# A change to a kernel

A Trainium2 kernel in raw Bass. Each change is traced through the code before it is run; then its result is given, and at the end why.

## The inputs

From the reference program:

~~~python
kernel_name = 'mk_adj_preln_d1_adj_r2_6f37b6'
_drawn_inputs = setup_inputs
def setup_inputs(seed: int=0):
    np.random.seed(seed)
    _w = jnp.asarray
    def _rec_inputs():
        import jax
        import jax.numpy as jnp
        _gk = jax.random.key(seed)
        x = -0.0005207 + 1.001 * jax.random.normal(jax.random.fold_in(_gk, 1), (4096, 128), jnp.float32)
        _a = jax.random.bernoulli(jax.random.fold_in(_gk, 2), 0.000976562, (4096, 4096))
        _a = jnp.logical_or(_a, jnp.swapaxes(_a, -1, -2))
        _a = jnp.logical_or(_a, jnp.eye(4096, dtype=bool))
        _af = _a.astype(jnp.float32)
        _af = _af * jax.random.uniform(jax.random.fold_in(_gk, 3), (4096, 4096), jnp.float32, 0.05, 1)
        adj = _af
        return (x, adj)
    x, adj = _rec_inputs()
    def _L0_gnn_setup():
        import jax, jax.numpy as jnp
        import numpy as np
        D_IN = 128
        D_ATTN = 64
        STEPS = 2
        TOP_P = 0.9
        TAU = 1.0
        LN_EPS = 1e-05
        N_NODES = 4096
        def _top_p_attention(X, W1, W2, W3):
            q = X @ W1.T @ W2.T
            k = X @ W3.T
            logits = q @ k.T / TAU
            probs = jax.nn.softmax(logits, axis=-1)
            idx = jnp.argsort(-probs, axis=-1)
            sp = jnp.take_along_axis(probs, idx, axis=-1)
            cs = jnp.cumsum(sp, axis=-1)
            keep_sorted = cs - sp < TOP_P
            rows = jnp.arange(probs.shape[0])[:, None]
            mask = jnp.zeros(probs.shape, dtype=bool).at[rows, idx].set(keep_sorted)
            A = probs * mask
            return A / jnp.maximum(A.sum(-1, keepdims=True), 1e-12)
        key = jax.random.key(seed)
        ks = jax.random.split(key, 8)
        N, d, da, steps = (N_NODES, D_IN, D_ATTN, STEPS)
        X = jax.random.normal(ks[0], (N, d), dtype=jnp.float32)
        S = jax.random.uniform(ks[1], (N, N), dtype=jnp.float32)
        W1 = jax.random.normal(ks[2], (da, d), dtype=jnp.float32) / np.sqrt(d)
        W2 = jax.random.normal(ks[3], (da, da), dtype=jnp.float32) / np.sqrt(da)
        W3 = jax.random.normal(ks[4], (da, d), dtype=jnp.float32) / np.sqrt(d)
        U1 = jax.random.normal(ks[5], (steps, d, d), dtype=jnp.float32) / np.sqrt(d)
        U2 = jax.random.normal(ks[6], (steps, d, d), dtype=jnp.float32) / np.sqrt(d)
        ln_g = jnp.ones((d,), dtype=jnp.float32)
        ln_b = jnp.zeros((d,), dtype=jnp.float32)
        return {'X': X, 'S': S, 'W1': W1, 'W2': W2, 'W3': W3, 'U1': U1, 'U2': U2, 'ln_g': ln_g, 'ln_b': ln_b}
    _L0_gnn_all = _L0_gnn_setup()
    _L0_gnn_in = {k: v for k, v in _L0_gnn_all.items() if k in ('W1', 'W2', 'W3', 'U1', 'U2', 'ln_g', 'ln_b')}
    del _L0_gnn_all
    return {'x': x, 'adj': adj, 'L0_gnn_W1': _L0_gnn_in['W1'], 'L0_gnn_W2': _L0_gnn_in['W2'], 'L0_gnn_W3': _L0_gnn_in['W3'], 'L0_gnn_U1': _L0_gnn_in['U1'], 'L0_gnn_U2': _L0_gnn_in['U2'], 'L0_gnn_ln_g': _L0_gnn_in['ln_g'], 'L0_gnn_ln_b': _L0_gnn_in['ln_b']}
def setup_inputs(seed=0):
    import zlib
    import numpy as np
    out = dict(_drawn_inputs(seed))
    spreads = {'L0_gnn_ln_g': (1.0, 0.2), 'L0_gnn_ln_b': (0.0, 0.1)}
    factors = {}
    for name, (base, spread) in spreads.items():
        noise = np.random.default_rng([zlib.crc32(name.encode()), seed]).standard_normal(out[name].shape)
        drawn = base * np.exp(spread * noise) if base else spread * noise
        out[name] = jnp.asarray(drawn.astype(out[name].dtype))
    for name, factor in factors.items():
        out[name] = (out[name] * factor).astype(out[name].dtype)
    return out
~~~

## The kernel

This version passes the check below. Parts that the changes do not touch are left out, as marked.

~~~python
import concourse.bass as bass
from concourse import mybir
from contextlib import ExitStack
def top_p_graph_mix(nc, x, adj_t, w1_t, w2_tt, w3_tt, u_t, gain, shift, ident_d, out, xf_rows):
    f32, f16, bf16, i32 = mybir.dt.float32, mybir.dt.float16, mybir.dt.bfloat16, mybir.dt.int32
    ALU, ACT, AX = mybir.AluOpType, mybir.ActivationFunctionType, mybir.AxisListType
    P = 128
    N, D = x.shape
    T = N // P
    PAIRS = T // 2
    GROUPS = T // 4
    STEPS = 2
    DE = D + 2
    CH = 1024
    NCH = N // CH
    SJ = 4
    NSC = T // 2 // SJ
    SEG = 256
    NSEG = N // SEG
    ROUNDS = 6
    NTOP = 8 * ROUNDS
    KQ = 10.0
    SHIFT = 13.0
    QS = 256.0
    LS = 1.0 / (QS * QS)
    TAIL = 0.1
    Z10 = 1.2815516
    B10 = 1.7549833
    LN_EPS = 1e-5
    EPS_COLLAPSE = 1.0 + 2.0 ** -22
    with ExitStack() as ctx:
        def sb(name, shape, dt=f32):
            return ctx.enter_context(nc.sbuf_tensor(name, shape, dt))
        def sem(name):
            return ctx.enter_context(nc.semaphore(name))
        e = [[sb(f"e{k}{v}", [P, N]) for v in range(2)] for k in range(2)]
        pm = [sb(f"pm{v}", [P, N]) for v in range(2)]
        hE = sb("hE", [P, T * DE])
        xaE = sb("xaE", [P, T * DE])
        xf = sb("xf", [P, T * D])
        q16 = sb("q16", [P, N], f16)
        k_hi = sb("k_hi", [P, N], f16)
        k_lo = sb("k_lo", [P, N], f16)
        junk = sb("junk", [P, N], bf16)
        s_ring = [sb(f"s_ring{i}", [P, SJ * 512]) for i in range(2)]
        pt = [sb(f"pt{i}", [P, 512]) for i in range(2)]
        out_t = sb("out_t", [P, 512])
        q1s = out_t[0:64, :]
        ident = sb("ident", [P, P])
        ones = sb("ones", [P, NTOP])
# ... lines 51 to 58 left out
        ks = sb("ks", [P, 1])
        ks16 = sb("ks16", [P, 1], f16)
        st32 = sb("st32", [P, 4 * T])
        mx = sb("mx", [P, 2 * NCH])
        cand = sb("cand", [P, 2 * NSEG * 8])
        top = sb("top", [P, 2 * NTOP])
        pre = sb("pre", [P, 2 * NTOP])
        wn = sb("wn", [P, 2 * NTOP])
        sm = sb("sm", [P, 64])
        flag = sb("flag", [P, 32])
        flag_t = sb("flag_t", [P, 32])
        flag_i = sb("flag_i", [P, 2], i32)
        cst = sb("cst", [P, 8])
        stat = [{n: sb(f"{n}{k}", [P, 2]) for n in
                 ("negm", "mu", "z", "lnr", "f", "g0", "g1", "g2", "nt", "hi", "q", "d",
                  "t0", "t1", "t2", "pw", "l0", "l1", "lo", "a", "b", "c")} for k in range(2)]
        lg = [ctx.enter_context(nc.psum_tensor(f"lg{i}", [P, CH], f32)) for i in range(2)]
        aux = [ctx.enter_context(nc.psum_tensor(f"aux{i}", [P, 512], f32)) for i in range(2)]
        sacc = ctx.enter_context(nc.psum_tensor("sacc", [P, 512], f32))
        pv = ctx.enter_context(nc.psum_tensor("pv", [P, 512], f32))
        RS = 264
        ld_x, ld_w = sem("ld_x"), sem("ld_w")
        consts = sem("consts")
        ln_a, ln_b, ln_c, ln_d = sem("ln_centred"), sem("ln_squares"), sem("ln_var"), sem("ln_rstd")
        h_ready = sem("h_ready")
        su_xt, su_xts, su_q1, su_q1s = sem("su_xt"), sem("su_xts"), sem("su_q1"), sem("su_q1s")
        su_qk, su_split, su_ks, su_mu, su_done = (sem("su_qk"), sem("su_split"), sem("su_ks"),
                                                  sem("su_mu"), sem("su_done"))
        s_loaded = [sem(f"s_loaded{i}") for i in range(2)]
        s_used = [sem(f"s_used{i}") for i in range(2)]
        l_ready, l_evac, neg_ready = sem("l_ready"), sem("l_evac"), sem("neg_ready")
        act_step, pool_t = sem("act_step"), sem("pool_t")
        masked, aux_ready, pt_ready, pt_used = sem("masked"), sem("aux_ready"), sem("pt_ready"), sem("pt_used")
        pv_read = sem("pv_read")
        s_evac, st_ready, s_scaled = sem("s_evac"), sem("st_ready"), sem("s_scaled")
        zf_stored = sem("zf_stored")
        ld_f, fin_tr, fin_ts, fin_z, fin_h, fin_out, stored, fin_free = (sem("ld_f"), sem("fin_tr"), sem("fin_ts"),
                                                               sem("fin_z"), sem("fin_h"), sem("fin_out"), sem("stored"), sem("fin_free"))
        def row_tile(buf, t, w=D):
            return buf[:, bass.ds(t * DE, w)]
# ... lines 99 to 105 left out
        FT = [pm[0][:, 512 * a:512 * (a + 1)] for a in range(4)]
        gsb, bsb = pm[1][:, 0:D], pm[1][:, D:2 * D]
        us = [pm[1][:, D * (2 + a):D * (3 + a)] for a in range(4)]
        def by_tile(buf, n=T, w=D):
            return buf.rearrange("p (t d) -> p t d", d=w)
        block = ctx.enter_context(nc.Block())
        @block.sync
        def _(sp):
# ... lines 114 to 116 left out
            for s in range(STEPS):
                def blocks(g, first=False):
                    for c in range(2 * NSC):
                        i = c % 2
                        if not (first and c < 2):
                            sp.wait_ge(s_used[i], (s * GROUPS + g) * NSC + c // 2)
                        sp.dma_start(s_ring[i][:], adj_t[bass.ds(g, 1), c].rearrange("g p n -> (g p) n")
                                     ).then_inc(s_loaded[i], 16)
                blocks(0, s == 0)
                with sp.Fori(1, GROUPS) as g:
                    blocks(g)
            sp.wait_ge(fin_h, 1)
            sp.wait_ge(zf_stored, 16 * GROUPS)
            sp.dma_start(by_tile(x_fin[:]), x.rearrange("(t p) d -> p t d", p=P)).then_inc(ld_f, 16)
            sp.dma_start(fin_src[:].rearrange("p (g n) -> p g n", n=4 * D), xf_rows.rearrange("g p n -> p g n")).then_inc(ld_f, 16)
            for a in range(4):
                sp.dma_start(us[a], u_t[a]).then_inc(ld_f, 16)
            sp.dma_start(gsb, gain).then_inc(ld_f, 16)
            sp.dma_start(bsb, shift).then_inc(ld_f, 16)
            sp.wait_ge(fin_out, 1)
            sp.dma_start(out.rearrange("(t p) d -> p t d", p=P), by_tile(h2[:])).then_inc(stored, 16)
            sp.wait_ge(stored, 16)
        @block.gpsimd
        def _(pool):
            def op(ins):
                pool.drain()
            g_ = nc.gpsimd
            tt, ts = g_.tensor_tensor, g_.tensor_scalar
            for c, val in enumerate((0.5, 2.718281828459045, -1.0, -0.5)):
                g_.memset(cst[:, 2 * c:2 * c + 2], val)
            pool.drain()
            HALF, EULER, NEG1, NEGH = (cst[:, 2 * c:2 * c + 2] for c in range(4))
            def rstd(n):
                pool.wait_ge(ln_c, n + 1)
                v = st32[:, 2 * T:3 * T]
                op(ts(v, v, 1.0 / D, LN_EPS, ALU.mult, ALU.add))
                tt(v, v, NEGH[:, 0:1].broadcast_to([P, T]), ALU.pow).then_inc(ln_d, 1)
            def pair(s, pr, k):
                gp = s * PAIRS + pr
                m = {n: t_[:] for n, t_ in stat[k].items()}
                z, d, t0, t1, t2, q, a, b, c = (m[n] for n in ("z", "d", "t0", "t1", "t2", "q", "a", "b", "c"))
                def clip(o, src, lo, hi):
                    for v in range(2):
                        c_ = slice(v, v + 1)
                        ts(o[:, c_], src[:, c_], lo[:, c_], hi if isinstance(hi, float) else hi[:, c_], ALU.max, ALU.min)
                    pool.drain()
                pool.wait_ge(act_step, 4 * gp + 1)
                op(tt(a, m["lnr"], m["mu"], ALU.subtract))
                op(ts(a, a, 2.0, 1e-6, ALU.mult, ALU.max))
                op(tt(b, a, HALF, ALU.pow))
                op(ts(m["pw"], b, 1.0 / B10, None, ALU.mult))
                op(tt(a, a, m["mu"], ALU.add))
                op(ts(b, b, -Z10, None, ALU.mult))
                op(tt(a, a, b, ALU.add))
                op(tt(t0, EULER, a, ALU.pow))
                op(ts(d, z, TAIL, None, ALU.mult))
                op(ts(m["lo"], d, 1.01 / N, None, ALU.mult))
                clip(t0, t0, m["lo"], 0.98)
                ts(m["nt"], t0, -1.0, None, ALU.mult).then_inc(pool_t, 1)
                pool.wait_ge(act_step, 4 * gp + 2)
                op(tt(b, d, NEG1, ALU.pow))
                op(ts(a, m["g0"], 0.5, N / 2, ALU.mult, ALU.add))
                op(tt(a, a, t0, ALU.mult))
                op(tt(a, a, m["f"], ALU.add))
                op(tt(m["l0"], z, a, ALU.subtract))
                op(tt(b, b, m["l0"], ALU.mult))
                op(ts(b, b, 1e-6, None, ALU.max))
                op(ts(c, m["pw"], -1.0, None, ALU.mult))
                op(tt(c, b, c, ALU.pow))
                op(ts(c, c, 0.25, 4.0, ALU.max, ALU.min))
                op(tt(t1, t0, c, ALU.mult))
                clip(t1, t1, m["lo"], 0.98)
                ts(m["nt"], t1, -1.0, None, ALU.mult).then_inc(pool_t, 1)
                op(tt(a, m["l0"], NEG1, ALU.pow))
                op(tt(a, a, t0, ALU.mult))
                op(tt(a, a, t0, ALU.mult))
                op(tt(a, a, m["pw"], ALU.mult))
                op(ts(q, a, KQ, 2.0, ALU.mult, ALU.min))
                def secant(ta, tb, tc, la, lb, ga, gb):
                    op(tt(a, ga, gb, ALU.subtract))
                    op(ts(a, a, 0.5, None, ALU.mult))
                    op(tt(b, ta, tb, ALU.add))
                    op(tt(b, b, a, ALU.mult))
                    op(ts(b, b, 0.5, None, ALU.mult))
                    op(tt(lb, la, b, ALU.add))
                    op(tt(b, tb, ta, ALU.subtract))
                    op(tt(a, a, b, ALU.mult))
                    op(tt(b, b, b, ALU.mult))
                    op(ts(c, q, KQ, None, ALU.mult))
                    op(tt(a, a, c, ALU.add))
                    op(tt(c, q, q, ALU.mult))
                    op(tt(b, b, c, ALU.add))
                    op(tt(a, a, NEG1, ALU.pow))
                    op(tt(a, a, b, ALU.mult))
                    op(ts(q, a, KQ, None, ALU.mult))
                    op(tt(c, tb, NEG1, ALU.pow))
                    op(tt(a, a, c, ALU.mult))
                    op(tt(b, d, lb, ALU.subtract))
                    op(tt(a, a, b, ALU.mult))
                    op(tt(tc, tb, a, ALU.add))
                    op(ts(a, tb, 0.6, None, ALU.mult))
                    op(ts(b, tb, 1.6, None, ALU.mult))
                    clip(tc, tc, a, b)
                    clip(tc, tc, m["lo"], 0.98)
                pool.wait_ge(act_step, 4 * gp + 3)
                secant(t0, t1, t2, m["l0"], m["l1"], m["g0"], m["g1"])
                ts(m["nt"], t2, -1.0, None, ALU.mult).then_inc(pool_t, 1)
                pool.wait_ge(act_step, 4 * gp + 4)
                secant(t1, t2, t0, m["l1"], m["l0"], m["g1"], m["g2"])
                op(ts(a, q, SHIFT / KQ, None, ALU.mult))
                op(tt(a, a, t0, ALU.add))
                op(ts(b, m["g2"], 40.0 - N, 2.0, ALU.is_le, ALU.mult))
                for v in range(2):
                    last = ts(m["hi"][:, v:v + 1], a[:, v:v + 1], b[:, v:v + 1], None, ALU.max)
                last.then_inc(pool_t, 1)
            rstd(0)
            for s in range(STEPS):
                def group(g):
                    for u in range(2):
                        pair(s, 2 * g + u, u)
                def store(g):
                    pool.wait_ge(s_scaled, GROUPS + g + 1)
                    pool.dma_start(xf_rows[bass.ds(g, 1)].rearrange("g p n -> (g p) n"), zf[:]).then_inc(zf_stored, 16)
                if s == 0:
                    with pool.Fori(0, GROUPS) as g:
                        group(g)
                else:
                    group(0)
                    with pool.Fori(1, GROUPS) as g:
                        pair(s, 2 * g, 0)
                        store(g - 1)
                        pair(s, 2 * g + 1, 1)
                    store(GROUPS - 1)
            rstd(1)
            rstd(2)
        @block.scalar
        def _(act):
            a_ = nc.scalar.activation
            def squares(n, dst, src):
                act.wait_ge(ln_a, n + 1)
                a_(dst, src, ACT.Square).then_inc(ln_b, 1)
            def setup(s):
                for c in range(N // 512):
                    i = 8 * s + c
                    act.wait_ge(su_xt, i + 1)
                    if c >= 2:
                        act.wait_ge(su_qk, i - 1)
                    a_(pt[c % 2][:], aux[c % 2][:], ACT.Copy).then_inc(su_xts, 1)
                    act.wait_ge(su_q1, i + 1)
                    a_(q1s, sacc[0:64, :], ACT.Copy).then_inc(su_q1s, 1)
            def exponentials(s, pr, k):
                gp = s * PAIRS + pr
                m = stat[k]
                act.wait_ge(neg_ready, gp + 1)
                for v in range(2):
                    a_(e[k][v][:], e[k][v][:], ACT.Exp, bias=m["negm"][:, v:v + 1], scale=LS,
                       accum_out=m["z"][:, v:v + 1])
                act.drain()
                a_(m["lnr"][:], m["z"][:], ACT.Ln, scale=1.0 / N).then_inc(act_step, 1)
                for n, names in enumerate((("f", "g0"), ("g1",), ("g2",))):
                    act.wait_ge(pool_t, 4 * gp + n + 1)
                    for name in names:
                        for v in range(2):
                            last = a_(junk[:], e[k][v][:], ACT.Relu if name == "f" else ACT.Sign,
                                      bias=m["nt"][:, v:v + 1], accum_out=m[name][:, v:v + 1])
                            if not (name == names[-1] and v == 1):
                                act.drain()
                    last.then_inc(act_step, 1)
                    if n < 2:
                        act.drain()
                    else:
                        act.drain()
            def transposed(s, pr):
                gp = s * PAIRS + pr
                for i in range(16):
                    idx = 16 * gp + i
                    act.wait_ge(aux_ready, idx + 1)
                    if s > 0 or i >= 2 or not isinstance(pr, int) or pr > 0:
                        act.wait_ge(pt_used, idx - 1)
                    a_(pt[i % 2][:], aux[i % 2][:], ACT.Copy).then_inc(pt_ready, 1)
            def propagated(s, g):
                act.wait_ge(s_used[1], (s * GROUPS + g + 1) * NSC)
                a_(out_t[:], sacc[:], ACT.Copy).then_inc(s_evac, 1)
            squares(0, pm[0][:], e[0][0][:])
            for s in range(STEPS):
                setup(s)
                exponentials(s, 0, 0)
                exponentials(s, 1, 1)
                transposed(s, 0)
                with act.Fori(1, GROUPS) as g:
                    exponentials(s, 2 * g, 0)
                    propagated(s, g - 1)
                    transposed(s, 2 * g - 1)
                    exponentials(s, 2 * g + 1, 1)
                    transposed(s, 2 * g)
                propagated(s, GROUPS - 1)
                transposed(s, PAIRS - 1)
            squares(1, sq[:], h2[:])
            for g in range(GROUPS):
                for a in range(4):
                    i = 4 * g + a
                    act.wait_ge(fin_tr, i + 1)
                    if g > 0 and a == 0:
                        act.wait_ge(fin_z, g)
                    a_(FT[a], aux[a % 2][:], ACT.Copy).then_inc(fin_ts, 1)
            squares(2, sq[:], h2[:])
        @block.vector
        def _(dve):
            v_ = nc.vector
            B = "p t d -> p t d"
            def op(ins):
                dve.drain()
            def ln_centre(n, buf, w_out=None):
                b3 = by_tile(buf)
                mean = st32[:, 0:T]
                op(v_.tensor_reduce(mean, b3, AX.X, ALU.add))
                op(v_.tensor_scalar(mean, mean, 1.0 / D, None, ALU.mult))
                v_.tensor_tensor(b3, b3, mean.unsqueeze(2).broadcast_to([P, T, D]), ALU.subtract).then_inc(ln_a, 1)
            def ln_var(n, sqb):
                dve.wait_ge(ln_b, n + 1)
                v_.tensor_reduce(st32[:, 2 * T:3 * T], by_tile(sqb), AX.X, ALU.add).then_inc(ln_c, 1)
                dve.wait_ge(ln_d, n + 1)
            rstd_b = st32[:, 2 * T:3 * T].unsqueeze(2).broadcast_to([P, T, D])
            def relu_rows(dst3, src):
                v_.scalar_tensor_tensor(dst3, by_tile(src), 0.0, rstd_b, ALU.max, ALU.mult).then_inc(h_ready, 1)
            def split(s):
                for c in range(N // 512):
# ... lines 344 to 346 left out
                    qp, kp = lg[c % 2][:, 0:512], lg[c % 2][:, 512:1024]
                    v_.tensor_scalar(qhi, qp, QS, None, ALU.mult)
                    op(v_.tensor_scalar(k_hi[:, cols], kp, QS, None, ALU.mult))
                    v_.tensor_copy(q16[0:64, cols], qhi[0:64, :])
                    v_.scalar_tensor_tensor(q16[64:128, cols], qp[64:128, :], QS, qhi[64:128, :], ALU.mult, ALU.subtract)
                    v_.scalar_tensor_tensor(k_lo[:, cols], kp, QS, k_hi[:, cols], ALU.mult, ALU.subtract
                                            ).then_inc(su_split, 1)
                    dve.drain()
                op(v_.tensor_reduce(ks[:], k_hi[:], AX.X, ALU.add))
                v_.tensor_scalar(ks16[:], ks[:], 1.0 / N, None, ALU.mult).then_inc(su_ks, 1)
                dve.wait_ge(su_mu, s + 1)
                v_.tensor_scalar(mu_row[:], sacc[:, 0:T], LS, None, ALU.mult).then_inc(su_done, 1)
                dve.drain()
            def evacuate(s, pr, k):
                gp = s * PAIRS + pr
                for v in range(2):
                    for c in range(NCH):
                        i = v * NCH + c
                        dve.wait_ge(l_ready, 2 * NCH * gp + i + 1)
                        v_.tensor_scalar(e[k][v][:, CH * c:CH * (c + 1)], lg[i % 2][:], 1.0, None, ALU.mult, ALU.max,
                                         accum_out=mx[:, i:i + 1]).then_inc(l_evac, 1)
                dve.drain()
                m = stat[k]
                op(v_.tensor_reduce(sm[:, 60:62], mx[:].rearrange("p (v c) -> p v c", c=NCH), AX.X, ALU.max))
                op(v_.tensor_scalar(m["negm"][:], sm[:, 60:62], -LS, None, ALU.mult))
                v_.tensor_tensor(m["mu"][:], mu_row[:, bass.ds(2 * pr, 2)], m["negm"][:], ALU.add).then_inc(neg_ready, 1)
                dve.drain()
            LH, V8, TC, OK, DONE, TS, LOB, HIB, HI, A1, A2, A3, PAR = (sm[:, 2 * i:2 * i + 2] for i in range(13))
            def window_masks(k):
                for v in range(2):
                    v_.scalar_tensor_tensor(pm[v][:], e[k][v][:], HI[:, v:v + 1], e[k][v][:], ALU.is_lt, ALU.mult,
                                            accum_out=LH[:, v:v + 1])
                dve.drain()
# ... lines 380 to 408 left out
            def open_rows(reg):
                op(v_.tensor_tensor(A2, DONE[:, 0:1].broadcast_to([P, 2]), DONE, ALU.mult))
                op(v_.tensor_scalar(flag[:, 0:1], A2[:, 1:2], 0.5, None, ALU.is_lt))
                op(v_.transpose(flag_t[:], flag[:]))
                op(v_.tensor_reduce(flag_t[:, 0:1], flag_t[:, 0:32], AX.X, ALU.max))
                for q in range(1, 4):
                    v_.tensor_copy(flag_t[0:1, q:q + 1], flag_t[32 * q:32 * q + 1, 0:1])
                dve.drain()
                op(v_.tensor_reduce(flag_i[0:1, 0:1], flag_t[0:1, 0:4], AX.X, ALU.max))
                dve.load(reg, flag_i[0:1, 0:1])
# ... lines 419 to 454 left out
            def settle():
                op(v_.tensor_scalar(A1, DONE, -1.0, 1.0, ALU.mult, ALU.add))
                op(v_.tensor_tensor(A1, A1, OK, ALU.mult))
                op(v_.tensor_tensor(A2, A1, TC, ALU.mult))
                op(v_.tensor_tensor(TS, TS, A2, ALU.add))
                op(v_.tensor_tensor(DONE, DONE, A1, ALU.add))
            def attended(s, pr, u):
                gp = s * PAIRS + pr
                dve.wait_ge(pt_used, 16 * gp + 16)
                dst = xaE if s == 0 else hE
                for v in range(2):
# ... lines 466 to 474 left out
                for v in range(2):
                    last = v_.tensor_scalar(row_tile(dst, 2 * pr + v), pv[:, DE * v:DE * v + D], sm[:, 40 + v:41 + v],
                                            None, ALU.mult)
                last.then_inc(pv_read, 1)
                dve.drain()
            def scaled(s, g):
                dve.wait_ge(st_ready, s * GROUPS + g + 1)
                w = fw[s]
                prev = src_f[s][:, bass.ds(g * (4 * w), 4 * w)].rearrange("p (t d) -> p t d", d=w)[:, :, 0:D]
# ... lines 484 to 493 left out
            def finish(s, pr, k, reg, between):
                gp = s * PAIRS + pr
                m = stat[k]
                dve.wait_ge(pool_t, 4 * gp + 4)
                v_.tensor_copy(HI, m["hi"][:])
                v_.memset(DONE, 0.0)
# ... lines 500 to 504 left out
                if s > 0 or not isinstance(pr, int) or pr > 0:
                    dve.wait_ge(aux_ready, 16 * gp)
                window_masks(k)
                between()
# ... lines 509 to 520 left out
            for buf in (hE, xaE):
                last = v_.memset(by_tile(buf[:], T, DE)[:, :, D:DE], 1.0)
            last.then_inc(consts, 1)
            dve.wait_ge(ld_x, 16)
            ln_centre(0, e[0][0][:])
# ... lines 526 to 528 left out
            for s in range(STEPS):
                split(s)
                evacuate(s, 0, 0)
                evacuate(s, 1, 1)
                def group(g, first=False, last=False):
                    for u in range(2):
                        pr = 2 * g + u
                        def between():
                            if not (first and u == 0):
                                attended(s, pr - 1, 1 - u)
                            if u == 0 and not first:
                                scaled(s, g - 1)
                        finish(s, pr, u, reg, between)
                        if not last:
                            evacuate(s, pr + 2, u)
# ... lines 544 to 572 left out
        def _(pe):
            mm, tr = nc.tensor.matmul, nc.tensor.transpose
            def setup(s):
                if s == 0:
                    pe.wait_ge(ld_w, 64)
                    pe.wait_ge(consts, 1)
                    pe.wait_ge(h_ready, 1)
                else:
                    pe.wait_ge(pv_read, PAIRS)
                    pe.wait_ge(s_scaled, GROUPS)
                for c in range(N // 512):
                    i = 8 * s + c
                    if c >= 2:
                        pe.wait_ge(su_xts, i - 1)
                    for m in range(4):
                        last = tr(aux[c % 2][:, P * m:P * (m + 1)], row_tile(srcE[s], 4 * c + m), ident[:])
                    last.then_inc(su_xt, 1)
                    pe.wait_ge(su_xts, i + 1)
                    if i > 0:
                        pe.wait_ge(su_q1s, i)
                    mm(sacc[0:64, :], w1[:], pt[c % 2][:], start=True, stop=True).then_inc(su_q1, 1)
                    pe.wait_ge(su_q1s, i + 1)
                    if c >= 2:
                        pe.wait_ge(su_split, i - 1)
                    mm(lg[c % 2][:, 0:512], w2[:], q1s, start=True, stop=True)
                    mm(lg[c % 2][:, 512:1024], w3[:], pt[c % 2][:], start=True, stop=True).then_inc(su_qk, 1)
                pe.wait_ge(su_ks, s + 1)
                for t in range(T):
                    last = mm(sacc[:, t:t + 1], q16[:, P * t:P * (t + 1)], ks16[:], start=True, stop=True)
                last.then_inc(su_mu, 1)
                pe.wait_ge(su_done, s + 1)
            def logits(s, pr, i):
                v, c = divmod(i, NCH)
                idx = 2 * NCH * (s * PAIRS + pr) + i
                if s > 0 or i >= 2 or not isinstance(pr, int) or pr > 0:
                    pe.wait_ge(l_evac, idx - 1)
                q = q16[:, bass.ds((2 * pr + v) * P, P)]
                for h in range(2):
                    o = lg[i % 2][:, 512 * h:512 * (h + 1)]
                    cols = slice(CH * c + 512 * h, CH * c + 512 * (h + 1))
                    mm(o, q, k_hi[:, cols], start=True, stop=False)
                    last = mm(o, q, k_lo[:, cols], start=False, stop=True)
                last.then_inc(l_ready, 1)
            def propagate(s, g, u):
                if u == 0 and (not isinstance(g, int) or g > 0):
                    pe.wait_ge(s_scaled, s * GROUPS + g)
                for c in range(NSC):
                    cc = NSC * u + c
                    i = cc % 2
                    pe.wait_ge(s_loaded[i], 16 * ((s * GROUPS + g) * NSC + cc // 2 + 1))
                    for j in range(SJ):
                        n = cc * SJ + j
                        last = mm(sacc[:], src_f[s][:, n * fw[s]:n * fw[s] + D], s_ring[i][:, 512 * j:512 * (j + 1)],
                                  start=n == 0, stop=n == T - 1)
                        if s == 0:
                            for m in range(4):
                                last = mm(pv[:, RS + m:RS + m + 1], s_ring[i][:, 512 * j + P * m:512 * j + P * (m + 1)],
                                          ones[:, 0:1], start=c == 0 and j == 0 and m == 0,
                                          stop=c == NSC - 1 and j == SJ - 1, skip_group_check=True)
                    last.then_inc(s_used[i], 1)
            def attend(s, pr, v, q):
                idx = 16 * (s * PAIRS + pr) + 8 * v + q
                pe.wait_ge(pt_ready, idx + 1)
                for j in range(4):
                    t = 4 * q + j
                    last = mm(pv[:, DE * v:DE * v + D + 1], pt[q % 2][:, P * j:P * (j + 1)],
                              row_tile(srcE[s], t, D + 1), start=t == 0, stop=t == T - 1)
                last.then_inc(pt_used, 1)
            def iteration(s, g, u, last_group=False):
                pr = 2 * g + u
                gp = s * PAIRS + pr
                started = s > 0 or u > 0 or not isinstance(g, int) or g > 0
                if not last_group:
                    logits(s, pr + 2, 0)
                    logits(s, pr + 2, 1)
                if s == 0 and started:
                    pe.wait_ge(pv_read, gp)
                propagate(s, g, u)
                if s > 0:
                    pe.wait_ge(pv_read, gp)
                for n in range(16):
                    v, q = divmod(n, 8)
                    if q == 0:
                        pe.wait_ge(masked, 2 * gp + v + 1)
                    if started or n >= 2:
                        pe.wait_ge(pt_ready, 16 * gp + n - 1)
                    for m in range(4):
                        t = 4 * q + m
                        last = tr(aux[q % 2][:, P * m:P * (m + 1)], pm[v][:, P * t:P * (t + 1)], ident[:])
                    last.then_inc(aux_ready, 1)
                    if n > 0:
                        attend(s, pr, *divmod(n - 1, 8))
                    if v == 1 and q < 6 and not last_group:
                        logits(s, pr + 2, 2 + q)
                attend(s, pr, 1, 7)
                if u == 1:
                    pe.wait_ge(s_evac, s * GROUPS + g + 1)
                    for m in range(4):
                        last = tr(sacc[:, P * m:P * (m + 1)], out_t[:, P * m:P * (m + 1)], ident[:])
                    last.then_inc(st_ready, 1)
            for s in range(STEPS):
                setup(s)
                for pr in range(2):
                    for i in range(2 * NCH):
                        logits(s, pr, i)
                for u in range(2):
                    iteration(s, 0, u)
                with pe.Fori(1, GROUPS - 1) as g:
                    for u in range(2):
                        iteration(s, g, u)
                for u in range(2):
                    iteration(s, GROUPS - 1, u, last_group=True)
            pe.wait_ge(ld_f, 16 * 8)
            rows = ((xf, D), (xaE, DE), (fin_src, D), (hE, DE))
            for g in range(GROUPS):
                for a, (src, w) in enumerate(rows):
                    i = 4 * g + a
                    if i >= 2:
                        pe.wait_ge(fin_ts, i - 1)
                    for m in range(4):
                        t = 4 * g + m
                        last = tr(aux[a % 2][:, P * m:P * (m + 1)], src[:, w * t:w * t + D], ident[:])
                    last.then_inc(fin_tr, 1)
                pe.wait_ge(fin_ts, 4 * g + 4)
                if g >= 2:
                    pe.wait_ge(fin_free, g - 1)
                for m in range(4):
                    for a in range(4):
                        last = mm(lg[g % 2][:, P * m:P * (m + 1)], FT[a][:, P * m:P * (m + 1)], us[a],
                                  start=a == 0, stop=a == 3)
                last.then_inc(fin_z, 1)
    return nc
_IN = ["x", "adj_t", "w1_t", "w2_tt", "w3_tt", "u_t", "gain", "shift", "ident"]
def kernel(x, adj, L0_gnn_W1, L0_gnn_W2, L0_gnn_W3, L0_gnn_U1, L0_gnn_U2, L0_gnn_ln_g, L0_gnn_ln_b):
# ... lines 707 to 723 left out
    args = [nc.dram_tensor(f"in_{k}", arrays[k].shape, mybir.dt.from_np(arrays[k].dtype), kind="ExternalInput").ap()
            for k in _IN]
    out = nc.dram_tensor("out_0", x.shape, mybir.dt.float32, kind="ExternalOutput").ap()
    rows = nc.dram_tensor("xf_rows", (n // 512, 128, 512), mybir.dt.float32, kind="Internal").ap()
# ... lines 728 to 731 left out
~~~

## The check

Each version is built for the chip and then run in the instruction-level simulator with its race detector on. The run must end, and the outputs must be finite and agree with the reference within bounds. A version can fail by a data race, a semaphore race, a deadlock, NaN or inf, wrong values, a read of memory that it has not written, or a refusal by the build. The simulator fills memory that was never written with NaN and refuses most reads of bytes that still belong to an earlier tile.

## Change 1, to the kernel above

~~~diff
--- before.py
+++ after.py
@@ -27,6 +27,7 @@
     Z10 = 1.2815516
     B10 = 1.7549833
     LN_EPS = 1e-5
+    LNR = 2.0 ** -8
     EPS_COLLAPSE = 1.0 + 2.0 ** -22
     with ExitStack() as ctx:
         def sb(name, shape, dt=f32):
@@ -68,10 +69,10 @@
         flag = sb("flag", [P, 32])
         flag_t = sb("flag_t", [P, 32])
         flag_i = sb("flag_i", [P, 2], i32)
-        cst = sb("cst", [P, 8])
-        stat = [{n: sb(f"{n}{k}", [P, 2]) for n in
-                 ("negm", "mu", "z", "lnr", "f", "g0", "g1", "g2", "nt", "hi", "q", "d",
-                  "t0", "t1", "t2", "pw", "l0", "l1", "lo", "a", "b", "c")} for k in range(2)]
+        cst = sb("cst", [P, 16])
+        stat = [{n: sb(f"st_{n}{k}", [P, 2]) for n in
+                 ("negm", "mu", "z", "f", "g0", "g1", "g2", "nt", "hi", "q", "d",
+                  "t0", "t1", "t2", "pw", "npw", "l0", "l1", "lo", "w", "bh", "kq", "bb", "it", "a", "b", "c")} for k in range(2)]
         lg = [ctx.enter_context(nc.psum_tensor(f"lg{i}", [P, CH], f32)) for i in range(2)]
         aux = [ctx.enter_context(nc.psum_tensor(f"aux{i}", [P, 512], f32)) for i in range(2)]
         sacc = ctx.enter_context(nc.psum_tensor("sacc", [P, 512], f32))
@@ -142,10 +143,10 @@
                 pool.drain()
             g_ = nc.gpsimd
             tt, ts = g_.tensor_tensor, g_.tensor_scalar
-            for c, val in enumerate((0.5, 2.718281828459045, -1.0, -0.5)):
+            for c, val in enumerate((0.5, 2.718281828459045, -1.0, -0.5, 1.0 / N, LNR, -LNR, float(N))):
                 g_.memset(cst[:, 2 * c:2 * c + 2], val)
             pool.drain()
-            HALF, EULER, NEG1, NEGH = (cst[:, 2 * c:2 * c + 2] for c in range(4))
+            HALF, EULER, NEG1, NEGH, R_N, POSR, NEGR, NUM = (cst[:, 2 * c:2 * c + 2] for c in range(8))
             def rstd(n):
                 pool.wait_ge(ln_c, n + 1)
                 v = st32[:, 2 * T:3 * T]
@@ -161,71 +162,82 @@
                         ts(o[:, c_], src[:, c_], lo[:, c_], hi if isinstance(hi, float) else hi[:, c_], ALU.max, ALU.min)
                     pool.drain()
                 pool.wait_ge(act_step, 4 * gp + 1)
-                op(tt(a, m["lnr"], m["mu"], ALU.subtract))
-                op(ts(a, a, 2.0, 1e-6, ALU.mult, ALU.max))
+                op(tt(a, z, R_N, ALU.mult))
+                op(tt(b, a, NEGR, ALU.pow))
+                op(tt(a, a, POSR, ALU.pow))
+                op(tt(a, a, b, ALU.subtract))
+                op(ts(b, m["mu"], 2.0 * LNR, None, ALU.mult))
+                op(tt(a, a, b, ALU.subtract))
+                op(ts(a, a, 1.0 / LNR, 1e-6, ALU.mult, ALU.max))
                 op(tt(b, a, HALF, ALU.pow))
-                op(ts(m["pw"], b, 1.0 / B10, None, ALU.mult))
                 op(tt(a, a, m["mu"], ALU.add))
-                op(ts(b, b, -Z10, None, ALU.mult))
-                op(tt(a, a, b, ALU.add))
+                op(ts(c, b, -Z10, None, ALU.mult))
+                op(tt(a, a, c, ALU.add))
                 op(tt(t0, EULER, a, ALU.pow))
-                op(ts(d, z, TAIL, None, ALU.mult))
-                op(ts(m["lo"], d, 1.01 / N, None, ALU.mult))
+                op(ts(m["lo"], z, 1.01 * TAIL / N, None, ALU.mult))
                 clip(t0, t0, m["lo"], 0.98)
                 ts(m["nt"], t0, -1.0, None, ALU.mult).then_inc(pool_t, 1)
+                op(ts(d, z, TAIL, None, ALU.mult))
+                op(tt(c, d, NEG1, ALU.pow))
+                op(ts(m["pw"], b, 1.0 / B10, None, ALU.mult))
+                op(ts(m["npw"], b, -1.0 / B10, None, ALU.mult))
+                op(tt(q, t0, t0, ALU.mult))
+                op(tt(q, q, m["pw"], ALU.mult))
                 pool.wait_ge(act_step, 4 * gp + 2)
-                op(tt(b, d, NEG1, ALU.pow))
-                op(ts(a, m["g0"], 0.5, N / 2, ALU.mult, ALU.add))
-                op(tt(a, a, t0, ALU.mult))
-                op(tt(a, a, m["f"], ALU.add))
-                op(tt(m["l0"], z, a, ALU.subtract))
-                op(tt(b, b, m["l0"], ALU.mult))
+                op(tt(b, m["g0"], NUM, ALU.add))
+                op(tt(b, b, t0, ALU.mult))
+                op(ts(b, b, 0.5, None, ALU.mult))
+                op(tt(b, b, m["f"], ALU.add))
+                op(tt(m["l0"], z, b, ALU.subtract))
+                op(tt(b, c, m["l0"], ALU.mult))
                 op(ts(b, b, 1e-6, None, ALU.max))
-                op(ts(c, m["pw"], -1.0, None, ALU.mult))
-                op(tt(c, b, c, ALU.pow))
+                op(tt(c, b, m["npw"], ALU.pow))
                 op(ts(c, c, 0.25, 4.0, ALU.max, ALU.min))
                 op(tt(t1, t0, c, ALU.mult))
                 clip(t1, t1, m["lo"], 0.98)
                 ts(m["nt"], t1, -1.0, None, ALU.mult).then_inc(pool_t, 1)
-                op(tt(a, m["l0"], NEG1, ALU.pow))
-                op(tt(a, a, t0, ALU.mult))
-                op(tt(a, a, t0, ALU.mult))
-                op(tt(a, a, m["pw"], ALU.mult))
+                op(ts(a, m["l0"], 1e-9, None, ALU.max))
+                op(tt(a, a, NEG1, ALU.pow))
+                op(tt(a, a, q, ALU.mult))
                 op(ts(q, a, KQ, 2.0, ALU.mult, ALU.min))
-                def secant(ta, tb, tc, la, lb, ga, gb):
+                def before_count(ta, tb):
+                    op(tt(m["w"], ta, tb, ALU.add))
+                    op(ts(m["w"], m["w"], 0.25, None, ALU.mult))
+                    op(tt(b, tb, ta, ALU.subtract))
+                    op(ts(m["bh"], b, 0.5, None, ALU.mult))
+                    op(ts(m["kq"], q, KQ, None, ALU.mult))
+                    op(tt(b, b, b, ALU.mult))
+                    op(tt(c, q, q, ALU.mult))
+                    op(tt(m["bb"], b, c, ALU.add))
+                    op(tt(m["it"], tb, NEG1, ALU.pow))
+                    op(ts(b, tb, 0.6, None, ALU.mult))
+                    op(ts(c, tb, 1.6, None, ALU.mult))
+                def secant(tb, tc, la, lb, ga, gb):
                     op(tt(a, ga, gb, ALU.subtract))
-                    op(ts(a, a, 0.5, None, ALU.mult))
-                    op(tt(b, ta, tb, ALU.add))
-                    op(tt(b, b, a, ALU.mult))
-                    op(ts(b, b, 0.5, None, ALU.mult))
-                    op(tt(lb, la, b, ALU.add))
-                    op(tt(b, tb, ta, ALU.subtract))
-                    op(tt(a, a, b, ALU.mult))
-                    op(tt(b, b, b, ALU.mult))
-                    op(ts(c, q, KQ, None, ALU.mult))
-                    op(tt(a, a, c, ALU.add))
-                    op(tt(c, q, q, ALU.mult))
-                    op(tt(b, b, c, ALU.add))
+                    op(tt(q, a, m["w"], ALU.mult))
+                    op(tt(lb, la, q, ALU.add))
+                    op(tt(a, a, m["bh"], ALU.mult))
+                    op(tt(a, a, m["kq"], ALU.add))
                     op(tt(a, a, NEG1, ALU.pow))
-                    op(tt(a, a, b, ALU.mult))
-                    op(ts(q, a, KQ, None, ALU.mult))
-                    op(tt(c, tb, NEG1, ALU.pow))
-                    op(tt(a, a, c, ALU.mult))
-                    op(tt(b, d, lb, ALU.subtract))
-                    op(tt(a, a, b, ALU.mult))
+                    op(tt(q, a, m["bb"], ALU.mult))
+                    op(tt(a, q, m["it"], ALU.mult))
+                    op(tt(tc, d, lb, ALU.subtract))
+                    op(tt(a, a, tc, ALU.mult))
                     op(tt(tc, tb, a, ALU.add))
-                    op(ts(a, tb, 0.6, None, ALU.mult))
-                    op(ts(b, tb, 1.6, None, ALU.mult))
-                    clip(tc, tc, a, b)
+                    clip(tc, tc, b, c)
                     clip(tc, tc, m["lo"], 0.98)
+                before_count(t0, t1)
                 pool.wait_ge(act_step, 4 * gp + 3)
-                secant(t0, t1, t2, m["l0"], m["l1"], m["g0"], m["g1"])
+                secant(t1, t2, m["l0"], m["l1"], m["g0"], m["g1"])
                 ts(m["nt"], t2, -1.0, None, ALU.mult).then_inc(pool_t, 1)
+                op(ts(q, q, KQ, None, ALU.mult))
+                before_count(t1, t2)
                 pool.wait_ge(act_step, 4 * gp + 4)
-                secant(t1, t2, t0, m["l1"], m["l0"], m["g1"], m["g2"])
-                op(ts(a, q, SHIFT / KQ, None, ALU.mult))
+                secant(t2, t0, m["l1"], m["l0"], m["g1"], m["g2"])
+                op(ts(a, q, SHIFT, None, ALU.mult))
                 op(tt(a, a, t0, ALU.add))
                 op(ts(b, m["g2"], 40.0 - N, 2.0, ALU.is_le, ALU.mult))
+                ts(q, q, KQ, None, ALU.mult)
                 for v in range(2):
                     last = ts(m["hi"][:, v:v + 1], a[:, v:v + 1], b[:, v:v + 1], None, ALU.max)
                 last.then_inc(pool_t, 1)
@@ -264,53 +276,68 @@
                     a_(pt[c % 2][:], aux[c % 2][:], ACT.Copy).then_inc(su_xts, 1)
                     act.wait_ge(su_q1, i + 1)
                     a_(q1s, sacc[0:64, :], ACT.Copy).then_inc(su_q1s, 1)
-            def exponentials(s, pr, k):
+            def propagated(s, g):
+                act.wait_ge(s_used[1], (s * GROUPS + g + 1) * NSC)
+                a_(out_t[:], sacc[:], ACT.Copy).then_inc(s_evac, 1)
+            def exp(s, pr, k, v):
                 gp = s * PAIRS + pr
                 m = stat[k]
-                act.wait_ge(neg_ready, gp + 1)
-                for v in range(2):
-                    a_(e[k][v][:], e[k][v][:], ACT.Exp, bias=m["negm"][:, v:v + 1], scale=LS,
-                       accum_out=m["z"][:, v:v + 1])
+                if v == 0:
+                    act.wait_ge(neg_ready, gp + 1)
+                last = a_(e[k][v][:], e[k][v][:], ACT.Exp, bias=m["negm"][:, v:v + 1], scale=LS,
+                          accum_out=m["z"][:, v:v + 1])
+                if v == 1:
+                    last.then_inc(act_step, 1)
+            def probe(s, pr, k, n, name, v, first=False, last=False):
                 act.drain()
-                a_(m["lnr"][:], m["z"][:], ACT.Ln, scale=1.0 / N).then_inc(act_step, 1)
-                for n, names in enumerate((("f", "g0"), ("g1",), ("g2",))):
-                    act.wait_ge(pool_t, 4 * gp + n + 1)
-                    for name in names:
-                        for v in range(2):
-                            last = a_(junk[:], e[k][v][:], ACT.Relu if name == "f" else ACT.Sign,
-                                      bias=m["nt"][:, v:v + 1], accum_out=m[name][:, v:v + 1])
-                            if not (name == names[-1] and v == 1):
-                                act.drain()
-                    last.then_inc(act_step, 1)
-                    if n < 2:
-                        act.drain()
-                    else:
-                        act.drain()
-            def transposed(s, pr):
+                if first:
+                    act.wait_ge(pool_t, 4 * (s * PAIRS + pr) + n + 1)
+                m = stat[k]
+                i = a_(junk[:], e[k][v][:], ACT.Relu if name == "f" else ACT.Sign,
+                       bias=m["nt"][:, v:v + 1], accum_out=m[name][:, v:v + 1])
+                if last:
+                    i.then_inc(act_step, 1)
+            def transposed(s, pr, lo, hi):
                 gp = s * PAIRS + pr
-                for i in range(16):
+                for i in range(lo, hi):
                     idx = 16 * gp + i
                     act.wait_ge(aux_ready, idx + 1)
                     if s > 0 or i >= 2 or not isinstance(pr, int) or pr > 0:
                         act.wait_ge(pt_used, idx - 1)
                     a_(pt[i % 2][:], aux[i % 2][:], ACT.Copy).then_inc(pt_ready, 1)
-            def propagated(s, g):
-                act.wait_ge(s_used[1], (s * GROUPS + g + 1) * NSC)
-                a_(out_t[:], sacc[:], ACT.Copy).then_inc(s_evac, 1)
+            EARLY = 4
+            def phase(s, p, k, before, after, group_end=None):
+                exp(s, p, k, 0)
+                if before:
+                    transposed(s, p - 2, EARLY, EARLY + 3)
+                exp(s, p, k, 1)
+                if before:
+                    transposed(s, p - 2, EARLY + 3, 16)
+                probe(s, p, k, 0, "f", 0, first=True)
+                probe(s, p, k, 0, "f", 1)
+                probe(s, p, k, 0, "g0", 0)
+                probe(s, p, k, 0, "g0", 1, last=True)
+                probe(s, p, k, 1, "g1", 0, first=True)
+                probe(s, p, k, 1, "g1", 1, last=True)
+                if group_end is not None:
+                    propagated(s, group_end)
+                probe(s, p, k, 2, "g2", 0, first=True)
+                if after:
+                    transposed(s, p - 1, 0, EARLY // 2)
+                probe(s, p, k, 2, "g2", 1, last=True)
+                if after:
+                    transposed(s, p - 1, EARLY // 2, EARLY)
             squares(0, pm[0][:], e[0][0][:])
             for s in range(STEPS):
                 setup(s)
-                exponentials(s, 0, 0)
-                exponentials(s, 1, 1)
-                transposed(s, 0)
+                phase(s, 0, 0, False, False)
+                phase(s, 1, 1, False, True)
                 with act.Fori(1, GROUPS) as g:
-                    exponentials(s, 2 * g, 0)
-                    propagated(s, g - 1)
-                    transposed(s, 2 * g - 1)
-                    exponentials(s, 2 * g + 1, 1)
-                    transposed(s, 2 * g)
+                    phase(s, 2 * g, 0, True, True, group_end=g - 1)
+                    phase(s, 2 * g + 1, 1, True, True)
+                transposed(s, PAIRS - 2, EARLY, 16)
                 propagated(s, GROUPS - 1)
-                transposed(s, PAIRS - 1)
+                transposed(s, PAIRS - 1, 0, 16)
             squares(1, sq[:], h2[:])
             for g in range(GROUPS):
                 for a in range(4):
@@ -660,10 +687,11 @@
                         t = 4 * q + m
                         last = tr(aux[q % 2][:, P * m:P * (m + 1)], pm[v][:, P * t:P * (t + 1)], ident[:])
                     last.then_inc(aux_ready, 1)
+                    if n in (3, 4, 5) and not last_group:
+                        logits(s, pr + 2, 2 * n - 4)
+                        logits(s, pr + 2, 2 * n - 3)
                     if n > 0:
                         attend(s, pr, *divmod(n - 1, 8))
-                    if v == 1 and q < 6 and not last_group:
-                        logits(s, pr + 2, 2 + q)
                 attend(s, pr, 1, 7)
                 if u == 1:
                     pe.wait_ge(s_evac, s * GROUPS + g + 1)
~~~

### Trace

1. The diff, hunk by hunk.
 - `LNR = 2.0 ** -8`: a constant.
 - `cst` becomes 16 wide. The `stat` names gain `st_`, lose `lnr`, and add `npw, w, bh, kq, bb, it`.
 - Pool memsets eight constant pairs and unpacks eight.
 - `pair`: the logarithm comes from powers, work moves ahead of waits, and `secant` is split into `before_count` and `secant`. It touches `pool_t`, `act_step`, `q`, `nt` and `hi`.
 - Scalar: `phase` mixes `exp`, `probe`, `transposed` and `propagated`. It touches `e`, `z`, `junk`, `aux`, `pt`, `sacc`, `out_t`, `act_step`, `pt_ready` and `s_evac`.
 - PE: logits 2..7 of pair pr+2 move to n = 3, 4, 5 (`lg`, `l_ready`).

2. Space and names. The growth is 32 + 10*8 = 112 bytes per partition before padding. Lines 51 to 58 are left out, so a total cannot be formed. The `st_` names are mutually distinct, and the prefix keeps `w1` from being a tensor name here. No printed line reads `lnr` any more. Hidden DVE lines may read `stat`; the printed code shows only `hi`, `negm` and `mu` used outside Pool and Act.

3. Constants. Pairs c = 0..7 cover columns 0..15 of `cst`, and `range(8)` matches the eight names. `pool.drain()` follows the memsets, so each new operand is written before use. All are SBUF, so Pool meets no PSUM.

4. Is the new logarithm right? `a` = z/N, then a^r - a^-r = 2 sinh(r ln a). Subtracting 2r*mu and dividing by r gives about 2(ln a - mu), as before. With r = 1/256 and |ln a| under 8.4, the cubic term is about 2e-4 relative. Float32 rounding near 1 is multiplied by 256, so about 3e-5. This feeds only the starting threshold `t0`, `pw` and `npw`. `z` includes the maximum's own exponential, so the base is positive. No NaN enters here.

5. Are temporaries overwritten too soon? `b` = sqrt(a) survives through `c` = -Z10*b to `pw` and `npw`; `clip` works on `t0`, `lo` and 0.98 only. `c` = 1/d is held over the wait and used in `tt(b, c, m["l0"], ...)`. `q` = t0²*pw is held until `tt(a, a, q, ...)`. `l0` = z - ((g0+N)*t0*0.5 + f) equals the old formula.

6. Secant. In `before_count`, `w` = (ta+tb)/4, `bh` = (tb-ta)/2, `kq` = KQ*q, `bb` = (tb-ta)²+q², and `b`, `c` are the clip bounds. `secant` touches neither `b` nor `c` before `clip(tc, tc, b, c)`. It uses `q` as scratch, but the old `q` is already inside `kq` and `bb`. The result `q` lacks the factor KQ. The line `op(ts(q, q, KQ...))` restores it before the second `before_count`, and the end uses `q*SHIFT` where the old code used `q*KQ*SHIFT/KQ`. The second call writes `tc` = t0 with tb = t2, and t1 is needed only by `before_count`. The algebra agrees.

7. The final `ts(q, q, KQ, ...)` has no drain before the `hi` writes. Does the last `then_inc` cover it? The Trainium skill says each Q7 takes its instructions in order, and completion needs all eight cores' writes landed. So completion of the later instruction implies the earlier shares are done. `hi` and `q` do not overlap. Early overwrite of `q` by the same slot's next pair is held by `act_step`, via `neg_ready`, after `finish(pr)`.

8. Scalar counters. Per pair `act_step` rises on exp v=1, g0 v=1, g1 v=1 and g2 v=1: four, matching 4*gp+1..4. `pool_t` waits are 4*gp+1, +2, +3 for n = 0, 1, 2.
 Is z[0] covered by an increment on exp v=1, now without a drain between? The skill gives ScalarE as strict FIFO, and the increment fires on completion of the later exp, so z[0] precedes it.
 Every probe begins with `act.drain()`, which orders `e` after exp and `junk` after the previous probe. `nt` is rewritten only after the counted last probe of its stage.

9. PE order. n = 3, 4, 5 gives logits (2,3), (4,5), (6,7); 2*NCH = 8, so all eight appear in order. Each waits `l_evac` idx-1, so logit i needs i-2 evacuated from the same `lg`; no bank collision arises there. Does PE at n=3 block the DVE it awaits? `evacuate(pr+2)` follows `finish(pr)`, whose printed waits are `pool_t`, `aux_ready` 16*gp, `attended(pr-1)` and `scaled(g-1)`: none needs PE past iteration pr-1. The hidden lines of `finish` cannot be judged.

10. Does exp(p) deadlock on transposes? neg_ready(p) needs logits 0..7 of p, issued by n=5 of iteration p-2. At n=5 PE needs pt_ready 16*gp+4, and attend(3) at n=4 needs the same: copies 0..3. EARLY = 4, and phase(p-1) makes exactly those, two between the g2 probes and two after. attend(4), which needs copy 4, comes after logits 6 and 7. First trip: phase(1) runs `transposed(0, 0, 4)`, then phase(2) waits neg_ready 3. It closes with no copy to spare.

11. Copies inside phase(p-1): copy 3 needs aux_ready 4 and pt_used 16*gp+2. PE issues tr n=3 after pt_ready +2 and increments before its logits; attend(1) came at n=2. No circle.

12. Middle trip, p = 2g. `propagated(g-1)` needs propagate(g-1, u=1) in iteration 2g-1, hence iteration 2g-2 complete. Its copies 4..15 are made earlier in this same phase. For s=0 the `pv_read` wait needs attended(2g-2), inside finish(2g-1), whose probes ran in phase(2g-1). It clears.
 `out_t` is overwritten after the previous group's transposes: those precede the propagate whose `s_used` is awaited. `s_used[1]` gains two per u, four per group, NSC = 4.

13. Pool's `store(g-1)` at s=1 stands before pair(2g+1). It needs scaled(g-1), so st_ready, so iteration 2g-1 complete, so copies 4..15 of 2g-1. These sit in phase(2g+1) before its first pool wait, and exp(2g+1) needs only logits from n≤5 of iteration 2g-1. The required `s_evac` came in phase(2g). Not a cycle.

14. Last trip. phase(31... PAIRS-1 = 15) ends with copies 0..3 of pair 14. Correction: T = 32 gives PAIRS = 16 and GROUPS = 8, so the index is simply 15. Then copies 4..15 of 14, `propagated(7)`, and all 16 of pair 15 follow, each consecutive. With `last_group` no logits are issued. `s_evac` precedes the wait at the end of iteration 15. Setup of s=1 then finds every copy done.

15. Weighing. No fault is found. The riskiest new dependency is exp(p) against PE's logits at n=5, closed by `transposed(s, p - 1, EARLY // 2, EARLY)` with EARLY = 4. The remaining risk is hidden `finish` and `window_search` lines, and accuracy of starting thresholds. The forecast is that the version will pass.

Verdict before the run: it passes the check (chance of passing: 88 in 100).

### Result

The version passed the check.

## Why change 1 passed

A near version deadlocked:

~~~text
DeadlockException: Deadlock detected!
simulate(): machine quiescent with 47 timeline(s) still parked — deadlock:
  core 0 I-1573: parked on SemWait { wait: SyncWait { sync_type: semaphore, id: 123, ant_name: Some("neg_ready"), wait_mode: sem_ge_reg, wait_value: None, wait_reg: Some("Activation_tmp_1570") }, receive_overhead_ns: 8 }
  core 0 I-255: parked on SemWait { wait: SyncWait { sync_type: semaphore, id: 124, ant_name: Some("act_step"), wait_mode: sem_ge_reg, wait_value: None, wait_reg: Some("Pool_tmp_252") }, receive_overhead_ns: 35 }
[cut]
~~~

From that version to this one:

~~~diff
--- before.py
+++ after.py
@@ -290,8 +290,8 @@
                     last.then_inc(act_step, 1)
             def probe(s, pr, k, n, name, v, first=False, last=False):
+                act.drain()
                 if first:
                     act.wait_ge(pool_t, 4 * (s * PAIRS + pr) + n + 1)
                 m = stat[k]
-                act.drain()
                 i = a_(junk[:], e[k][v][:], ACT.Relu if name == "f" else ACT.Sign,
                        bias=m["nt"][:, v:v + 1], accum_out=m[name][:, v:v + 1])
@@ -688,9 +688,9 @@
                         last = tr(aux[q % 2][:, P * m:P * (m + 1)], pm[v][:, P * t:P * (t + 1)], ident[:])
                     last.then_inc(aux_ready, 1)
+                    if n in (3, 4, 5) and not last_group:
+                        logits(s, pr + 2, 2 * n - 4)
+                        logits(s, pr + 2, 2 * n - 3)
                     if n > 0:
                         attend(s, pr, *divmod(n - 1, 8))
-                    if n in (3, 5, 7) and not last_group:
-                        logits(s, pr + 2, n - 1)
-                        logits(s, pr + 2, n)
                 attend(s, pr, 1, 7)
                 if u == 1:
~~~

The change could most easily have broken where Scalar's exponentials for pair p meet PE's iteration p-2. `act.wait_ge(neg_ready, gp + 1)` needs all eight logits tiles of p. Before that wait Scalar copies only four blocks of p-2: `EARLY = 4`, with `transposed(s, p - 1, EARLY // 2, EARLY)` ending the phase before. At n = 5 the transposes wait for `pt_ready` 16*gp+4, which those four copies supply. Logits 6 and 7 are then issued, and only afterwards does `attend` for block 4 wait for 16*gp+5.

The near version put the logits after `attend`, at n = 3, 5, 7. At n = 5, `attend` for block 4 needs a fifth copy, which Scalar makes only after the exponential that waits on `neg_ready`. Logits 4 to 7 are never issued. The message fits: I-1573 is parked on `neg_ready` in a Scalar register wait, and I-255 is Pool parked on `act_step`. The PE wait is not printed; it is likely that `attend`'s `pt_ready`. The moved `act.drain()` adds no dependency between engines.

The rule comes from the code: each engine's in-order program must issue the logits before any wait that depends on them.

The trace in hindsight. Step 10 decided it: it counted copies 0..3 against PE's needs at n = 4 and n = 5 and saw that `attend` for block 4 comes after logits 6 and 7. The near version's deadlock fits that margin of zero.

Step 14 corrects its own index within the step: T = 32 gives PAIRS = 16.

Steps 2 and 9 left the unprinted lines open, and step 15 left the accuracy of the starting thresholds open. The pass settles these for the simulated run and the test's inputs; no run shows the chip.

To carry over. When a change interleaves two engines' work, count at each cross-engine wait how many items the other engine has produced by then, and check that what it waits for is issued before the first wait needing one item more.
